# A change to a kernel

A Trainium2 kernel in raw Bass. Each change is traced through the code before it is run; then its result is given, and at the end why.

## The inputs

From the reference program:

~~~python
kernel_name = 'mk_gnn_ffn_d2_gnn_r16_54af93'
~~~

The reference program's inputs, by name, type and shape:

~~~text
x: float32 [3125, 256]
src: int32 [103125]
dst: int32 [103125]
L0_gnn_W: float32 [256, 256]
L0_gnn_attn_l: float32 [8, 32]
L0_gnn_attn_r: float32 [8, 32]
L0_ffn_router_w1: float32 [256, 128]
L0_ffn_router_b1: float32 [128]
L0_ffn_router_w2: float32 [128, 6]
L0_ffn_router_b2: float32 [6]
L0_ffn_expert_w1: float32 [6, 256, 256]
L0_ffn_expert_b1: float32 [6, 256]
L0_ffn_expert_w2: float32 [6, 256, 256]
L0_ffn_expert_b2: float32 [6, 256]
L0_ffn_expert_w3: float32 [6, 256, 256]
L0_ffn_expert_b3: float32 [6, 256]
L1_gnn_W_self: float32 [256, 256]
L1_gnn_W_neigh: float32 [256, 256]
L1_gnn_b: float32 [256]
L1_ffn_gate_w: float32 [256, 16]
L1_ffn_gate_b: float32 [16]
L1_ffn_w1: float32 [16, 256, 512]
L1_ffn_b1: float32 [16, 512]
L1_ffn_w2: float32 [16, 512, 256]
L1_ffn_b2: float32 [16, 256]
L1_ffn_gamma: float32 [256]
L1_ffn_beta: float32 [256]
~~~

## The kernel

This version passes the check below. Parts that the changes do not touch are left out, as marked.

~~~python
from contextlib import ExitStack
import numpy as np
import concourse.bass as bass
from concourse import mybir
# ... lines 5 to 10 stand in the diff
AX_X = mybir.AxisListType.X
N, E, D = 3125, 103125, 256
HEADS, HD = 8, 32
TP, NT = 125, 25
GT = 4
GE = GT * 128
# ... lines 17 to 27 stand in the diff
TT = TH * 128
TM = 40
BT = 5
NB = NT // BT
TOK = BT * TP
CUTS = ((0, 313), (313, 312))
EPS = 1e-5
A1P = 3
# ... lines 36 to 42 stand in the diff
BE = CB * 128
NBT = -(-ETILES // CB)
NC = NBT * CB
BUF = 4
# ... lines 47 to 52 stand in the diff
    shape = list(a.shape)
    shape[axis] = n
    return a.broadcast_to(shape)
def rows(ap, n):
    return ap.partition_broadcast(n)
def open_counts(sp, *sems):
# ... lines 59 to 81 stand in the diff
        sb = lambda name, shape, dt: ctx.enter_context(nc.sbuf_tensor("e_" + name, shape, dt))
        d_rows, s_rows = sb("d_rows", [128, CH, 128], I32), sb("s_rows", [128, CH, 128], I32)
# ... lines 84 to 87 left out
        cmm = sb("cmm", [128, CH * 128, 2], F32)
        span = sb("span", [128, NC], F32)
        bmax = sb("bmax", [128, NBT], F32)
        smax, turns, laps, t1 = [sb(n, [128, 1], F32) for n in ("smax", "turns", "laps", "t1")]
        whole = sb("whole", [128, 1], I32)
# ... lines 93 to 95 left out
        cleared, padded, loaded, floats, turned, stats, stored, spread, pool_c = [
            sem(n) for n in ("cleared", "padded", "loaded", "floats", "turned", "stats", "stored", "spread", "pool_c")]
        ps = s.ps
        full = ETILES - 1
        rest = E - full * 128
        block = ctx.enter_context(nc.Block())
        @block.gpsimd
# ... lines 103 to 109 stand in the diff
            pool.drain()
            nc.gpsimd.affine_select(out=s.ident[:], in_=s.ident[:], compare_op=ALU.not_equal, fill=1.0, base=0,
                                    pattern=[[-1, 128]], channel_multiplier=1).then_inc(pool_c, 1)
            nc.gpsimd.iota(ioti[:], pattern=[[1, 128]], base=0, channel_multiplier=0).then_inc(pool_c, 1)
            nc.gpsimd.iota(parti[:], pattern=[[1, 1]], base=0, channel_multiplier=1).then_inc(pool_c, 1)
        @block.sync
        def _(sp):
            sp.wait_ge(cleared, 4)
            sp.dma_start(s.dpad[0:E], s.dst).then_inc(padded, 16)
            sp.dma_start(s.dpad[E:NG * GE], tail[:]).then_inc(padded, 16)
# ... lines 120 to 130 left out
            with nc.allow_non_contiguous_dma(reason="two numbers per chunk"):
                sp.dma_start(s.cmm.rearrange("(c p) m -> p c m", p=128), ext[:]).then_inc(stored, 16)
            sp.wait_ge(stored, 16)
            sp.dma_start(cmm[:].rearrange("p c m -> p (c m)"), rows(s.cmm.rearrange("c m -> (c m)"), 128)).then_inc(spread, 16)
# ... lines 135 to 137 left out
        def _(dve):
# ... lines 139 to 148 left out
            nc.vector.tensor_copy(smax[:], ext[:, 0, 0:1]).then_inc(stats, 1)
# ... lines 150 to 152 left out
            nc.vector.tensor_scalar(s.nident[:], s.ident[:], -BIG, None, ALU.mult)
            nc.vector.tensor_copy(expand[:], bc(s.ident[:], 2, W8)).then_inc(floats, 1)
# ... lines 155 to 161 stand in the diff
            nc.vector.tensor_copy(s.dcol[:], ps[:, 2:4, :].rearrange("p b c -> p (b c)")[:, 0:CH * 128])
            dve.drain()
            nc.vector.tensor_scalar(s.f0[:].rearrange("p (c a) -> p c a", a=8), ps[:, 4, 0:8 * CH].rearrange("p (a c) -> p c a", a=8),
                                    s.part[:, 1:2], None, ALU.add)
# ... lines 166 to 180 stand in the diff
            dve.drain()
            nc.vector.tensor_reduce(bmax[:], span[:].rearrange("p (b j) -> p b j", j=CB), AX_X, ALU.max)
            dve.drain()
            nc.vector.tensor_tensor(bmax[:], bmax[:], s.bmin[:], ALU.subtract)
            dve.drain()
            nc.vector.tensor_reduce(smax[:], bmax[:], AX_X, ALU.max)
# ... lines 187 to 203 stand in the diff
            pe.wait_ge(floats, 2)
            for k, f in ((0, s_f), (2, d_f)):
# ... lines 206 to 212 left out
            last.then_inc(turned, 1)
def stage_project(nc, s):
    with ExitStack() as ctx:
        sem = lambda name: ctx.enter_context(nc.semaphore("p_" + name))
        sb = lambda name, shape, dt: ctx.enter_context(nc.sbuf_tensor("p_" + name, shape, dt))
# ... lines 218 to 221 left out
        st6, mv = sb("st6", [TP, NT, 6], F32), sb("mv", [TP, NT, 2], F32)
        eps, half, rstd = sb("eps", [TP, NT], F32), sb("half", [TP, NT], F32), sb("rstd", [TP, NT], F32)
# ... lines 224 to 226 left out
        w_in, cleared, moments, scales, xn_ready, turned, xT_ready, summed, row_ready, row_out, nodes_ready = [
            sem(n) for n in ("w_in", "cleared", "moments", "scales", "xn_ready", "turned", "xT_ready", "summed", "row_ready", "row_out", "nodes_ready")]
        ps = s.ps
        block = ctx.enter_context(nc.Block())
# ... lines 231 to 249 left out
        def _(pool):
            nc.gpsimd.memset(blank[:], 0.0).then_inc(cleared, 1)
            nc.gpsimd.memset(row[:, :, RW - 1:RW], 1.0).then_inc(cleared, 1)
            nc.gpsimd.memset(nodes[:, :, 0:HEADS], 0.0)
            nc.gpsimd.memset(nodes[:, :, HEADS:2 * HEADS], -BIG).then_inc(cleared, 1)
            pool.wait_ge(moments, OPEN + 1)
            nc.gpsimd.tensor_tensor(rstd[:], eps[:], half[:], ALU.pow).then_inc(scales, 1)
# ... lines 257 to 280 left out
        def _(pe):
            with pe.Fori(0, NB) as b:
                i = b * BT
                def turn(u):
                    pe.wait_ge(xn_ready, OPEN + i + u + 1)
                    pe.wait_ge(xT_ready, OPEN + i + u + 1 - ago(u))
                    for c in range(2):
                        last = nc.tensor.transpose(ps[:, u % 2, c * 128:c * 128 + TP], xn[:, u, c * 128:(c + 1) * 128], s.ident[0:TP, 0:TP])
                    last.then_inc(turned, 1)
                def multiply(u):
                    pe.wait_ge(xT_ready, OPEN + i + u + 1)
                    pe.wait_ge(row_ready, OPEN + i + u + 1 - ago(u))
                    for c in range(2):
                        last = nc.tensor.matmul(ps[0:TP, 2 + u % 2, 0:RW - 1 + HEADS], xT[u % 2][:, c, :], wide[:, c, :], start=c == 0, stop=c == 1)
                    last.then_inc(summed, 1)
                in_turn(BT, [turn, multiply])
        @block.scalar
        def _(act):
            act.wait_ge(cleared, 3)
            with act.Fori(0, NB) as b:
                i = b * BT
                def take(u):
                    act.wait_ge(turned, OPEN + i + u + 1)
                    act.wait_ge(summed, OPEN + i + u + 1 - ago(u))
                    nc.scalar.copy(xT[u % 2][:], ps[:, u % 2, 0:256].rearrange("p (c n) -> p c n", c=2)[:, :, 0:TP]).then_inc(xT_ready, 1)
                def keep(u):
                    act.wait_ge(summed, OPEN + i + u + 1)
                    nc.scalar.copy(nodes[:, bass.ds(i + u, 1), 0:HEADS].rearrange("p t h -> p (t h)"), ps[0:TP, 2 + u % 2, RW - 1:RW - 1 + HEADS])
                    nc.scalar.copy(row[:, bass.ds(i + u, 1), 0:RW - 1].rearrange("p t d -> p (t d)"), ps[0:TP, 2 + u % 2, 0:RW - 1]).then_inc(row_ready, 1)
                in_turn(BT, [take, keep])
            act.drain()
            nc.scalar.copy(done[:], row[0:1, 0, 0:1]).then_inc(nodes_ready, 1)
def tile_of(buf, t):
    return buf[:, bass.ds(t, 1), :].rearrange("p t d -> p (t d)")
def in_turn(n, steps):
    for turn in range(n + len(steps) - 1):
        for lag, step in enumerate(steps):
            if 0 <= turn - lag < n:
                step(turn - lag)
def ago(u):
    return 2 if u else 1
def ln_moments(nc, dve, x, st6, mv, eps, half):
# ... lines 323 to 326 left out
    for t in range(NT):
        nc.vector.bn_aggr(mv[:, t, :], st6[:, t, :])
    dve.drain()
# ... lines 330 to 353 stand in the diff
    def __init__(self, q, k, u):
        self.q, self.k, self.u = q, k + u // BUF, u % BUF
        self.slot, self.side, self.i = u % BUF, u % 2, k * BUF + u
    def count(self, back=0):
        return self.q * NBT + self.i + OPEN + 1 - back
    def landed(self):
        per_pass = [16 * CB * len(range(u, NBT, BUF)) for u in range(BUF)]
        last = (NBT - 1) % BUF
# ... lines 362 to 374 left out
def stage_flash(nc, s):
    with ExitStack() as ctx:
        sem = lambda name: ctx.enter_context(nc.semaphore("f_" + name))
        sb = lambda name, shape, dt: ctx.enter_context(nc.sbuf_tensor("f_" + name, shape, dt))
        two = lambda name, shape, dt=F32: [sb(f"{name}{p}", shape, dt) for p in range(2)]
        buf = [sb(f"buf{u}", [128, CB, RW], F32) for u in range(BUF)]
        heads = [b[:, :, 0:RW - 1].rearrange("p j (h e) -> p j h e", e=HW) for b in buf]
        oh, ohT, away = two("oh", [128, CB, W128]), two("ohT", [W128, BE]), sb("away", [W128, BE], F32)
# ... lines 383 to 389 left out
        fc, t1, t2 = [sb(n, [128, NC], F32) for n in ("fc", "t1", "t2")]
        drel, crel = sb("drel", [128, NC], F32), sb("crel", [128, NC], F32)
        bfirst, nfirstw, cfirstw = sb("bfirst", [128, NBT], F32), sb("nfirstw", [128, NBT], F32), sb("cfirstw", [128, NBT], F32)
        base = sb("base", [1, NBT], I32)
        turn_at, lap_at, over, one = [sb(n, [128, 1], F32) for n in ("turn_at", "lap_at", "over", "one")]
        gathered = [sem(f"gathered{u}") for u in range(BUF)]
        drow_in, crow_in = [[sem(f"{n}{p}") for p in range(2)] for n in ("drow_in", "crow_in")]
        tops_in, tops_out, st_in, st_out = [sem(n) for n in ("tops_in", "tops_out", "st_in", "st_out")]
        begun, windows, kept, cmask_ready, spread, mx_ready, bmask_ready, folded, top_ready, look_ready, fo_ready = [sem(n) for n in (
            "begun", "windows", "kept", "cmask_ready", "spread", "mx_ready", "bmask_ready", "folded", "top_ready", "look_ready", "fo_ready")]
        left_ready, ohT_ready, looked, arg_ready, ex_ready, oh_ready, msg_ready, summed, merged = [sem(n) for n in (
            "left_ready", "ohT_ready", "looked", "arg_ready", "ex_ready", "oh_ready", "msg_ready", "summed", "merged")]
        ps = s.ps
        wide, wide2 = [ps[:, 2 * z:2 * z + 2, :].rearrange("p b c -> p (b c)").rearrange("p (h e) -> p h e", h=HEADS) for z in range(2)]
        look = [ps[:, 4, 256 * p:256 * p + 256].rearrange("p (j a h) -> p j a h", j=CB, a=2) for p in range(2)]
        acc = [ps[:, 5 + p, 0:RW] for p in range(2)]
        QJ = CB // 4
        block = ctx.enter_context(nc.Block())
# ... lines 408 to 511 left out
                def step(b, nxt, after, later):
                    if nxt:
                        spread_chunks(nxt)
                    look_up(b)
                    if nxt:
                        fold_chunks(nxt)
                    sum_up(b)
# ... lines 519 to 521 left out
            def column(tile, b):
                return tile[:, b.i:b.i + 1] if isinstance(b.i, int) else tile[:, bass.ds(b.i, 1)]
# ... lines 524 to 546 left out
                def step(b, nxt, after, later):
                    if nxt:
                        copy_left(nxt)
                    weigh(b)
                    if nxt:
                        turn_one_hot(nxt)
                        fade(nxt)
                each_batch(act, q, step)
        @block.vector
        def _(dve):
# ... lines 557 to 645 left out
            with dve.Fori(0, rounds(dve, s)) as q:
# ... lines 647 to 653 left out
                def step(b, nxt, after, later):
# ... lines 655 to 663 left out
                    if nxt:
                        batch_tops(nxt)
# ... lines 666 to 685 stand in the diff
        sb = lambda name, shape: ctx.enter_context(nc.sbuf_tensor(prefix + name, shape, F32))
        st6, eps, half = sb("st6", [TP, NT, 6]), sb("eps", [TP, NT]), sb("half", [TP, NT])
        block = ctx.enter_context(nc.Block())
        @block.vector
        def _(dve):
            ln_moments(nc, dve, s.x, st6, s.mv, eps, half)
            nc.vector.memset(st6[:], 0.0).then_inc(moments, 1)
            dve.wait_ge(scales, times)
        @block.gpsimd
        def _(pool):
            pool.wait_ge(moments, times)
            nc.gpsimd.tensor_tensor(s.rstd[:], eps[:], half[:], ALU.pow).then_inc(scales, 1)
def stage_join(nc, s):
    with ExitStack() as ctx:
        sem = lambda name: ctx.enter_context(nc.semaphore("j_" + name))
        sb = lambda name, shape, dt: ctx.enter_context(nc.sbuf_tensor("j_" + name, shape, dt))
        got = [sb(f"got{z}", [TP, BT, RW], F32) for z in range(2)]
        rs, rd = sb("rs", [TP, BT, HEADS], F32), sb("rd", [TP, BT], F32)
        v, low, ev, part = [[sb(f"{n}{z}", [TP, BT, D], F32) for z in range(2)] for n in ("v", "low", "ev", "part")]
        got_in = [sem(f"got_in{z}") for z in range(2)]
        low_ready, exp_ready, read = [sem(n) for n in ("low_ready", "exp_ready", "read")]
        block = ctx.enter_context(nc.Block())
        @block.sync
        def _(sp):
            for b in range(NB):
                if b >= 2:
                    sp.wait_ge(read, b - 1)
                sp.dma_start(got[b % 2][:], s.state[b * TOK:(b + 1) * TOK, :].rearrange("(t p) d -> p t d", p=TP)).then_inc(got_in[b % 2], 16)
        @block.scalar
        def _(act):
            for b in range(NB):
                act.wait_ge(low_ready, b + 1)
                nc.scalar.activation(ev[b % 2][:], low[b % 2][:], ACT.Exp).then_inc(exp_ready, 1)
        @block.vector
        def _(dve):
# ... lines 721 to 723 left out
            for b in range(NB):
# ... lines 725 to 733 left out
                nc.vector.tensor_tensor(v[z][:].rearrange("p j (h e) -> p j h e", e=HD), by_head[:, :, :, 0:HD], bc(rs[:], 3, HD), ALU.mult).then_inc(read, 1)
# ... lines 735 to 737 left out
                dve.drain()
                if b:
# ... lines 740 to 867 stand in the diff
        sb = lambda name, shape, dt: ctx.enter_context(nc.sbuf_tensor("k_" + name, shape, dt))
        w, sums = sb("w", [128, 2, D], F32), [sb(f"sums{z}", [128, 2, TP], F32) for z in range(2)]
        v = sb("v", [TP, BT, D], F32)
        w_in, taken, summed, read = [sem(n) for n in ("w_in", "taken", "summed", "read")]
        ps = s.ps
        block = ctx.enter_context(nc.Block())
        @block.sync
        def _(sp):
            open_counts(sp, taken, summed, read)
            sp.dma_start(w[:], s.ins["L1_gnn_W_neigh"].rearrange("(c k) n -> k c n", k=128)).then_inc(w_in, 16)
        @block.scalar
        def _(act):
            with act.Fori(0, NB) as b:
                for u in range(BT):
                    act.wait_ge(summed, OPEN + b * BT + u + 1 - ago(u))
                    nc.scalar.copy(sums[u % 2][:], s.accT[:, :, bass.ds((b * BT + u) * TP, TP)]).then_inc(taken, 1)
        @block.tensor
        def _(pe):
            pe.wait_ge(w_in, 16)
            with pe.Fori(0, NB) as b:
                for u in range(BT):
                    pe.wait_ge(taken, OPEN + b * BT + u + 1)
                    pe.wait_ge(read, OPEN + b * BT + u + 1 - ago(u))
# ... lines 891 to 907 left out
    def __init__(self, prefix, experts, hidden, out, out_chunks, out_bias):
        self.prefix, self.experts, self.hidden, self.out = prefix, experts, hidden, out
        self.out_chunks, self.out_bias = out_chunks, out_bias
        self.width = sum(n * kc * 128 for _, _, n, kc in hidden) + out_chunks * D
def stage_mixture(nc, s, m, second):
    with ExitStack() as ctx:
        X = m.experts
        sb = lambda name, shape, dt: ctx.enter_context(nc.sbuf_tensor(m.prefix + name, shape, dt))
# ... lines 916 to 920 left out
def route(nc, s, m, second, chosen, w12, pos, expert, tiles):
    X = m.experts
    XP = max(X, 8)
    with ExitStack() as ctx:
        sem = lambda name: ctx.enter_context(nc.semaphore(m.prefix + name))
        sb = lambda name, shape, dt: ctx.enter_context(nc.sbuf_tensor(m.prefix + name, shape, dt))
# ... lines 927 to 933 left out
        both, place, before = sb("both", [TP, NT, X], F32), sb("place", [TP, NT, X], F32), sb("before", [TP, NT + 1, X], F32)
# ... lines 935 to 938 left out
        consts, xn_ready, turned, xT_ready, scored, taken = [sem(n) for n in (
            "consts", "xn_ready", "turned", "xT_ready", "scored", "taken")]
# ... lines 941 to 943 left out
        ps = s.ps
        block = ctx.enter_context(nc.Block())
# ... lines 946 to 1008 left out
            def take(b):
                act.wait_ge(turned, b + 1)
                if b >= 2:
                    act.wait_ge(scored, b - 1)
                nc.scalar.copy(xT[b % 2][:].rearrange("p c (j n) -> p j c n", j=BT),
                               ps[:, 0:BT, 0:256].rearrange("p j (c n) -> p j c n", c=2)[:, :, :, 0:TP]).then_inc(xT_ready, 1)
# ... lines 1015 to 1036 left out
            def keep(b):
                dve.wait_ge(scored, b + 1)
                nc.vector.tensor_copy(score[:, b * BT:(b + 1) * BT, 0:X],
                                      ps[0:TP, 7, 0:BT * 16].rearrange("p (j x) -> p j x", j=BT)[:, :, 0:X]).then_inc(taken, 1)
# ... lines 1041 to 1100 left out
def run_experts(nc, s, m, expert, tiles):
    X, H = m.experts, m.hidden
    L = len(H)
    with ExitStack() as ctx:
        sem = lambda name: ctx.enter_context(nc.semaphore(m.prefix + name))
        sb = lambda name, shape, dt: ctx.enter_context(nc.sbuf_tensor(m.prefix + name, shape, dt))
        slots = lambda name, shape, n=SL: [sb(f"{name}{u}", shape, F32) for u in range(n)]
# ... lines 1108 to 1118 left out
        ps = s.ps
# ... lines 1120 to 1124 left out
        block = ctx.enter_context(nc.Block())
# ... lines 1126 to 1190 left out
                def take(u):
                    act.wait_ge(e_turned, OPEN + i + u + 1)
                    act.wait_ge(hid_sum[0], OPEN + i + u + 1 - 2)
                    nc.scalar.copy(eT[u % 2][:], xT_ps[u % 2]).then_inc(eT_ready, 1)
# ... lines 1195 to 1225 left out
        sem = lambda name: ctx.enter_context(nc.semaphore(m.prefix + name))
        sb = lambda name, shape, dt: ctx.enter_context(nc.sbuf_tensor(m.prefix + name, shape, dt))
# ... lines 1228 to 1236 left out
        block = ctx.enter_context(nc.Block())
# ... lines 1238 to 1300 left out
def stage_experts(nc, s):
# ... lines 1302 to 1305 left out
def stage_experts2(nc, s):
# ... lines 1307 to 1310 left out
def program(nc, ins, out, stages=99):
# ... lines 1312 to 1314 left out
    s.dpad = nc.dram_tensor("dpad", (NG * GE,), I32, kind="Internal").ap()
    s.cmm = nc.dram_tensor("cmm", (CH * 128, 2), F32, kind="Internal").ap()
# ... lines 1317 to 1323 stand in the diff
        sb = lambda name, shape, dt: ctx.enter_context(nc.sbuf_tensor(name, shape, dt))
        s.moments, s.scales, s.x_in, s.slots_out = [ctx.enter_context(nc.semaphore(n)) for n in ("moments", "scales", "x_in", "slots_out")]
        first_free = nc.free_semaphores[0]
# ... lines 1327 to 1337 stand in the diff
        s.mv, s.rstd = sb("mv", [TP, NT, 2], F32), sb("rstd", [TP, NT], F32)
        s.rdeg = sb("rdeg", [TP, NT], F32)
        first_stages = (stage_edges, stage_project, stage_flash, stage_join)
        for n, stage in enumerate(first_stages):
            if n < stages:
                stage(nc, s)
# ... lines 1344 to 1350 stand in the diff
    from concourse.bass_utils import run_bass_kernel_spmd
    nc = bacc.Bacc("TRN2", target_bir_lowering=False, num_devices=1)
# ... lines 1353 to 1361 left out
~~~

## The check

Each version is built for the chip and then run in the instruction-level simulator with its race detector on. The run must end, and the outputs must be finite and agree with the reference within bounds. A version can fail by a data race, a semaphore race, a deadlock, NaN or inf, wrong values, a read of memory that it has not written, or a refusal by the build. The simulator fills memory that was never written with NaN and refuses most reads of bytes that still belong to an earlier tile.

## Change 1, to the kernel above

~~~diff
--- before.py
+++ after.py
@@ -5,6 +5,7 @@
 F32 = mybir.dt.float32
 BF16 = mybir.dt.bfloat16
 I32 = mybir.dt.int32
+I16 = mybir.dt.int16
 U32 = mybir.dt.uint32
 ALU = mybir.AluOpType
 ACT = mybir.ActivationFunctionType
@@ -17,11 +18,8 @@
 SL = 4
 NG = -(-E // (GE * SL)) * SL
 NGS = NG // SL
-NG2 = NG // 2
 ETILES = -(-E // 128)
 CH = 7
-W32, W64 = 32, 64
-NPAD = N + W64
 FTW = D + HEADS
 BIG = 1.0e30
 TH = 2
@@ -36,7 +34,8 @@
 TW = A1P * 2 * HEADS + HEADS
 OPEN = SL
 assert NG % SL == 0 and (2 * N + 16 * (TT - 1)) // TT <= TM and TM % SL == 0 and TP * NT == N and (CH - 1) * 128 < NG * GT <= CH * 128
-W8, W128 = 8, 128
+W8, W16, W128 = 8, 16, 128
+NPAD = N + W128
 HW = HD + 1
 RW = HEADS * HW + 1
 CB = 16
@@ -47,6 +46,12 @@
 BODIES = NBT // BUF
 TAIL = NBT - BODIES * BUF
 NP2 = 27 * TP
+GC, GB = 3, 8
+DB = GC * GB
+NDB = NC // DB
+NGR = NDB * GB
+CELLS = NT * W16
+assert NDB * DB == NC and NDB % 2 == 0 and GB * W16 == 128
 FAR = 8192.0
 def bc(ap, axis, n):
     a = ap.unsqueeze(axis)
@@ -59,23 +64,23 @@
     for sem in sems:
         for one in sem if isinstance(sem, list) else [sem]:
             sp.sem_inc(one, OPEN)
-def floor_div(nc, dve, out, x, width, whole, t):
-    nc.vector.tensor_scalar(out, x, 1.0 / width, None, ALU.mult)
-    dve.drain()
-    nc.vector.tensor_copy(whole, out)
-    dve.drain()
-    nc.vector.tensor_copy(out, whole)
-    dve.drain()
-    nc.vector.scalar_tensor_tensor(out=t, in0=out, scalar=float(width), in1=x, op0=ALU.mult, op1=ALU.is_gt)
-    dve.drain()
-    nc.vector.tensor_tensor(out, out, t, ALU.subtract)
-    dve.drain()
-    nc.vector.tensor_scalar(t, out, float(width), float(width), ALU.mult, ALU.add)
-    dve.drain()
-    nc.vector.tensor_tensor(t, t, x, ALU.is_le)
-    dve.drain()
-    nc.vector.tensor_tensor(out, out, t, ALU.add)
-    dve.drain()
+def floor_div(on, eng, out, x, width, whole, t):
+    on.tensor_scalar(out, x, 1.0 / width, None, ALU.mult)
+    eng.drain()
+    on.tensor_copy(whole, out)
+    eng.drain()
+    on.tensor_copy(out, whole)
+    eng.drain()
+    on.scalar_tensor_tensor(out=t, in0=out, scalar=float(width), in1=x, op0=ALU.mult, op1=ALU.is_gt)
+    eng.drain()
+    on.tensor_tensor(out, out, t, ALU.subtract)
+    eng.drain()
+    on.tensor_scalar(t, out, float(width), float(width), ALU.mult, ALU.add)
+    eng.drain()
+    on.tensor_tensor(t, t, x, ALU.is_le)
+    eng.drain()
+    on.tensor_tensor(out, out, t, ALU.add)
+    eng.drain()
 def stage_edges(nc, s):
     with ExitStack() as ctx:
         sem = lambda name: ctx.enter_context(nc.semaphore("e_" + name))
@@ -103,7 +108,6 @@
         def _(pool):
             nc.gpsimd.memset(tail[:], -1).then_inc(cleared, 1)
             nc.gpsimd.memset(s.zero_rows[:], 0.0).then_inc(cleared, 1)
-            nc.gpsimd.memset(s.tick[:], 0.0)
             nc.gpsimd.memset(s_rows[:, CH - 1, :], 0).then_inc(cleared, 1)
             nc.gpsimd.memset(d_rows[:, CH - 1, :], -1).then_inc(cleared, 1)
             nc.gpsimd.memset(s.ident[:], 0.0)
@@ -155,7 +159,7 @@
             nc.vector.memset(s.ones[:], 1.0)
             dve.drain()
             nc.vector.tensor_scalar(s.niota8[:], s.iota[:, 0:W8], -1.0, None, ALU.mult)
-            floor_div(nc, dve, t1[:], s.part[:, 0:1], W8, whole[:], smax[:])
+            floor_div(nc.vector, dve, t1[:], s.part[:, 0:1], W8, whole[:], smax[:])
             nc.vector.scalar_tensor_tensor(out=s.part[:, 1:2], in0=t1[:], scalar=-float(W8), in1=s.part[:, 0:1], op0=ALU.mult, op1=ALU.add)
             dve.wait_ge(turned, 1)
             nc.vector.tensor_copy(s.scol[:], ps[:, 0:2, :].rearrange("p b c -> p (b c)")[:, 0:CH * 128])
@@ -166,15 +170,13 @@
             dve.wait_ge(spread, 16)
             first, final = cmm[:, 0:NC, 0], cmm[:, 0:NC, 1]
             nc.vector.tensor_copy(s.cmin[:], first)
-            g = s.gmm[:].rearrange("p (g m) -> p g m", m=2)
-            nc.vector.tensor_reduce(g[:, :, 0], cmm[:, 0:NG * GT, 0].rearrange("p (g j) -> p g j", j=GT), AX_X, ALU.min)
-            nc.vector.tensor_reduce(g[:, :, 1], cmm[:, 0:NG * GT, 1].rearrange("p (g j) -> p g j", j=GT), AX_X, ALU.max)
+            nc.vector.tensor_copy(s.cmax[:], final)
             nc.vector.tensor_reduce(s.bmin[:], first.rearrange("p (b j) -> p b j", j=CB), AX_X, ALU.min)
             nc.vector.tensor_tensor(span[:], final, first, ALU.subtract)
             dve.drain()
             nc.vector.tensor_reduce(smax[:], span[:], AX_X, ALU.max)
             dve.drain()
-            floor_div(nc, dve, turns[:], smax[:], W8, whole[:], t1[:])
+            floor_div(nc.vector, dve, turns[:], smax[:], W8, whole[:], t1[:])
             nc.vector.tensor_scalar(span[:], first, FAR / 2, None, ALU.is_lt)
             dve.drain()
             nc.vector.tensor_tensor(span[:], span[:], first, ALU.mult)
@@ -187,17 +189,12 @@
             dve.drain()
             nc.vector.tensor_scalar(smax[:], smax[:], float(W8 - 1), None, ALU.add)
             dve.drain()
-            floor_div(nc, dve, laps[:], smax[:], W128, whole[:], t1[:])
+            floor_div(nc.vector, dve, laps[:], smax[:], W128, whole[:], t1[:])
             nc.vector.tensor_scalar(turns[:], turns[:], 1.0, None, ALU.add)
             nc.vector.tensor_scalar(laps[:], laps[:], 1.0, None, ALU.add)
             dve.drain()
             nc.vector.tensor_scalar(s.lim[:], turns[:], float(W8), None, ALU.mult)
             nc.vector.tensor_tensor(s.rounds[:], turns[:], laps[:], ALU.mult)
-            nc.vector.tensor_tensor(span[:, 0:NG], g[:, :, 1], g[:, :, 0], ALU.subtract)
-            dve.drain()
-            nc.vector.tensor_reduce(smax[:], span[:, 0:NG], AX_X, ALU.max)
-            dve.drain()
-            nc.vector.tensor_copy(s.widest[:], smax[:])
         @block.tensor
         def _(pe):
             pe.wait_ge(pool_c, 3)
@@ -330,24 +327,6 @@
     nc.vector.tensor_scalar(eps[:], mv[:, :, 1], EPS, None, ALU.add)
     nc.vector.memset(half[:], -0.5)
     dve.drain()
-def passes(eng, s, width):
-    return eng.value_load(s.widest[0:1, 0:1], min_val=0, max_val=N - 1) // width + 1
-def gather_rows(nc, pool, s, width, sidx, dest, table, idx_ready, gathered, ticked):
-    with pool.Fori(0, passes(pool, s, width)) as r:
-        with pool.Fori(0, NGS) as k:
-            for p in range(2):
-                pool.wait_ge(idx_ready, OPEN + (r * NGS + k) * 2 + p + 1)
-                nc.gpsimd.tensor_tensor(s.tick[0:1, p:p + 1], s.tick[0:1, 2:3], s.tick[0:1, 3:4], ALU.add).then_inc(ticked, 1)
-                for u in (2 * p, 2 * p + 1):
-                    for j in range(GT):
-                        at = (u - 2 * p) * GT + j
-                        nc.gpsimd.indirect_dma_start(out=dest[u][:, j, :], out_offset=None, in_=table,
-                                                     in_offset=bass.IndirectOffsetOnAxis(ap=sidx[p][:, at:at + 1], axis=0)
-                                                     ).then_inc(gathered[u], 16)
-def put_indices(nc, act, s, sidx, idx_ready, free, ticked, b, k, p):
-    act.wait_ge(ticked, OPEN + b * 2 + p - 1)
-    act.wait_ge(free, OPEN + b * SL + 2 * p + 2 - SL)
-    nc.scalar.copy(sidx[p][:], s.scol[:, bass.ds(k * (SL * GT) + p * 2 * GT, 2 * GT)]).then_inc(idx_ready, 1)
 def rounds(eng, s):
     return eng.value_load(s.rounds[0:1, 0:1], min_val=1, max_val=1 << 14)
 class Batch:
@@ -666,20 +645,6 @@
                     merge(b)
                 each_batch(dve, q, step)
                 next_turn()
-def start_windows(nc, dve, s, first, firstw, col):
-    g = s.gmm[:].rearrange("p (g m) -> p g m", m=2)
-    nc.vector.tensor_copy(first[:], g[:, :, 0])
-    nc.vector.tensor_scalar(firstw[:], g[:, :, 0], s.part[:, col:col + 1], None, ALU.add)
-    dve.drain()
-def next_windows(nc, dve, first, firstw, width):
-    dve.drain()
-    nc.vector.tensor_scalar(first[:], first[:], float(width), None, ALU.add)
-    nc.vector.tensor_scalar(firstw[:], firstw[:], float(width), None, ALU.add)
-    dve.drain()
-def pair_offsets(nc, s, drel, first, k, p):
-    nc.vector.tensor_tensor(drel[:].rearrange("p (g j) -> p g j", g=2),
-                            s.dcol[:, bass.ds(k * (SL * GT) + p * 2 * GT, 2 * GT)].rearrange("p (g j) -> p g j", g=2),
-                            bc(first[:, bass.ds(k * SL + 2 * p, 2)], 2, GT), ALU.subtract)
 def normalise(nc, s, prefix, times):
     with ExitStack() as ctx:
         moments, scales = s.moments, s.scales
@@ -740,128 +705,275 @@
                     finish(b - 1)
             finish(NB - 1)
     normalise(nc, s, "n1_", 1)
+def stage_neighbours(nc, s):
+    with ExitStack() as ctx:
+        sb = lambda name, shape, dt: ctx.enter_context(nc.sbuf_tensor("nb_" + name, shape, dt))
+        s.h = sb("h", [TP, NT, D], F32)
+        s.table = sb("table", [128, CELLS], I16)
+        s.gmin, s.bmin2, s.slot0 = sb("gmin", [128, NGR], F32), sb("bmin2", [128, NDB], F32), sb("slot0", [128, NDB], F32)
+        s.rcol, s.qcol = sb("rcol", [128, NC], F32), sb("qcol", [128, NC], F32)
+        s.lim2, s.rounds2 = sb("lim2", [128, 1], F32), sb("rounds2", [128, 1], I32)
+        stage_share(nc, s)
+        stage_dense(nc, s)
 def stage_share(nc, s):
     with ExitStack() as ctx:
         sem = lambda name: ctx.enter_context(nc.semaphore("s_" + name))
         sb = lambda name, shape, dt: ctx.enter_context(nc.sbuf_tensor("s_" + name, shape, dt))
         w, brow = sb("w", [128, 2, D], F32), sb("brow", [1, D], F32)
-        h, hT = sb("h", [TP, BT, D], F32), [sb(f"hT{z}", [128, 2, TP], F32) for z in range(2)]
-        w_in, h_ready, h_out, h_free, turned, hT_ready, summed, kept = [sem(n) for n in ("w_in", "h_ready", "h_out", "h_free", "turned", "hT_ready", "summed", "kept")]
+        hT = [sb(f"hT{z}", [128, 2, TP], F32) for z in range(2)]
+        t1, t2, whole, cells = sb("t1", [128, NC], F32), sb("t2", [128, NC], F32), sb("whole", [128, NC], I32), sb("cells", [128, CELLS], I32)
+        gmax, reach, mask, gcol = sb("gmax", [128, NGR], F32), sb("reach", [128, NGR], F32), sb("mask", [128, GB], F32), sb("gcol", [128, 1], F32)
+        most, turns, laps, u1 = [sb(n, [128, 1], F32) for n in ("most", "turns", "laps", "u1")]
+        u2 = sb("u2", [128, 1], I32)
+        w_in, h_ready, turned, hT_ready, summed, kept, numbered = [sem(n) for n in ("w_in", "h_ready", "turned", "hT_ready", "summed", "kept", "numbered")]
         ps = s.ps
         block = ctx.enter_context(nc.Block())
         @block.sync
         def _(sp):
-            open_counts(sp, h_ready, h_free, turned, hT_ready, summed, kept)
+            open_counts(sp, h_ready, turned, hT_ready, summed, kept)
             sp.dma_start(w[:], s.ins["L1_gnn_W_self"].rearrange("(c k) n -> k c n", k=128)).then_inc(w_in, 16)
             sp.dma_start(brow[:], rows(s.ins["L1_gnn_b"], 1)).then_inc(w_in, 16)
-            with sp.Fori(0, NB) as b:
-                sp.wait_ge(h_ready, OPEN + b * BT + BT)
-                sp.dma_start(s.htab[bass.ds(b * TOK, TOK), :].rearrange("(t p) d -> p t d", p=TP), h[:]).then_inc(h_out, 16)
-                sp.wait_ge(h_out, 16 * b + 16)
-                sp.sem_inc(h_free, 1)
+        @block.gpsimd
+        def _(pool):
+            nc.gpsimd.memset(s.accT[:], 0.0)
+            nc.gpsimd.iota(cells[:], pattern=[[1, CELLS]], base=1, channel_multiplier=0).then_inc(numbered, 1)
         @block.vector
         def _(dve):
-            with dve.Fori(0, NB) as b:
-                i = b * BT
-                dve.wait_ge(h_free, OPEN + b)
-                for u in range(BT):
-                    dve.wait_ge(turned, OPEN + i + u + 1 - SL)
-                    nc.vector.tensor_scalar(h[:, u, :], tile_of(s.x, i + u), s.mv[:, bass.ds(i + u, 1), 0], s.rstd[:, bass.ds(i + u, 1)],
-                                            ALU.subtract, ALU.mult).then_inc(h_ready, 1)
-                for u in range(BT):
-                    dve.wait_ge(summed, OPEN + i + u + 1)
-                    nc.vector.tensor_copy(tile_of(s.own, i + u), ps[0:TP, 2 + u % 2, 0:D]).then_inc(kept, 1)
+            for t in range(NT):
+                nc.vector.tensor_scalar(s.h[:, t, :], s.x[:, t, :], s.mv[:, t, 0:1], s.rstd[:, t:t + 1], ALU.subtract, ALU.mult).then_inc(h_ready, 1)
+            on = nc.vector
+            by_batch = lambda x: x[:].rearrange("p (b g) -> p b g", g=GB)
+            by_three = lambda x: x[:].rearrange("p (g j) -> p g j", j=GC)
+            dve.wait_ge(numbered, 1)
+            on.tensor_copy(s.table[:], cells[:])
+            on.tensor_copy(t1[:], s.scol[:, 0:NC])
+            on.tensor_reduce(s.gmin[:], by_three(s.cmin), AX_X, ALU.min)
+            on.tensor_reduce(gmax[:], by_three(s.cmax), AX_X, ALU.max)
+            on.tensor_reduce(s.bmin2[:], s.cmin[:].rearrange("p (b j) -> p b j", j=DB), AX_X, ALU.min)
+            dve.drain()
+            on.tensor_tensor(gmax[:], gmax[:], s.gmin[:], ALU.subtract)
+            on.tensor_tensor(by_batch(reach), by_batch(s.gmin), bc(s.bmin2[:], 2, GB), ALU.subtract)
+            dve.drain()
+            on.scalar_tensor_tensor(out=reach[:], in0=s.gmin[:], scalar=FAR / 2, in1=reach[:], op0=ALU.is_lt, op1=ALU.mult)
+            on.tensor_reduce(most[:], gmax[:], AX_X, ALU.max)
+            floor_div(on, dve, s.qcol[:], t1[:], TP, whole[:], t2[:])
+            on.scalar_tensor_tensor(out=s.rcol[:], in0=s.qcol[:], scalar=-float(TP), in1=t1[:], op0=ALU.mult, op1=ALU.add)
+            dve.drain()
+            on.tensor_scalar(s.rcol[:], s.rcol[:], 1.0, None, ALU.add)
+            on.tensor_scalar(s.qcol[:], s.qcol[:], float(W16), 1.0, ALU.mult, ALU.add)
+            floor_div(on, dve, turns[:], most[:], W16, u2[:], u1[:])
+            on.tensor_reduce(most[:], reach[:], AX_X, ALU.max)
+            dve.drain()
+            on.tensor_scalar(most[:], most[:], float(W16 - 1), None, ALU.add)
+            dve.drain()
+            floor_div(on, dve, laps[:], most[:], W128, u2[:], u1[:])
+            on.tensor_scalar(turns[:], turns[:], 1.0, None, ALU.add)
+            on.tensor_scalar(laps[:], laps[:], 1.0, None, ALU.add)
+            dve.drain()
+            on.tensor_scalar(s.lim2[:], turns[:], float(W16), None, ALU.mult)
+            on.tensor_tensor(s.rounds2[:], turns[:], laps[:], ALU.mult)
+            floor_div(on, dve, gcol[:], s.part[:, 0:1], W16, u2[:], u1[:])
+            on.tensor_scalar(mask[:], s.iota[:, 0:GB], gcol[:], None, ALU.is_equal)
+            on.scalar_tensor_tensor(out=most[:], in0=gcol[:], scalar=-float(W16), in1=s.part[:, 0:1], op0=ALU.mult, op1=ALU.add)
+            dve.drain()
+            on.tensor_tensor(by_batch(reach), by_batch(s.gmin), bc(mask[:], 1, NDB), ALU.mult)
+            dve.drain()
+            on.tensor_reduce(s.slot0[:], by_batch(reach), AX_X, ALU.add)
+            dve.drain()
+            on.tensor_scalar(s.slot0[:], s.slot0[:], most[:], None, ALU.add)
         @block.tensor
         def _(pe):
+            def turn(t):
+                pe.wait_ge(h_ready, OPEN + t + 1)
+                pe.wait_ge(hT_ready, OPEN + t + 1 - 2)
+                for c in range(2):
+                    last = nc.tensor.transpose(ps[:, t % 2, c * 128:c * 128 + TP], s.h[:, t, c * 128:(c + 1) * 128], s.ident[0:TP, 0:TP])
+                last.then_inc(turned, 1)
+            def multiply(t):
+                pe.wait_ge(hT_ready, OPEN + t + 1)
+                pe.wait_ge(kept, OPEN + t + 1 - 2)
+                nc.tensor.matmul(ps[0:TP, 2 + t % 2, 0:D], s.ones[0:1, 0:TP], brow[:], start=True, stop=False)
+                for c in range(2):
+                    last = nc.tensor.matmul(ps[0:TP, 2 + t % 2, 0:D], hT[t % 2][:, c, :], w[:, c, :], start=False, stop=c == 1)
+                last.then_inc(summed, 1)
             pe.wait_ge(w_in, 32)
-            with pe.Fori(0, NB) as b:
-                i = b * BT
-                def turn(u):
-                    pe.wait_ge(h_ready, OPEN + i + u + 1)
-                    pe.wait_ge(hT_ready, OPEN + i + u + 1 - ago(u))
-                    for c in range(2):
-                        last = nc.tensor.transpose(ps[:, u % 2, c * 128:c * 128 + TP], h[:, u, c * 128:(c + 1) * 128], s.ident[0:TP, 0:TP])
-                    last.then_inc(turned, 1)
-                def multiply(u):
-                    pe.wait_ge(hT_ready, OPEN + i + u + 1)
-                    pe.wait_ge(kept, OPEN + i + u + 1 - ago(u))
-                    nc.tensor.matmul(ps[0:TP, 2 + u % 2, 0:D], s.ones[0:1, 0:TP], brow[:], start=True, stop=False)
-                    for c in range(2):
-                        last = nc.tensor.matmul(ps[0:TP, 2 + u % 2, 0:D], hT[u % 2][:, c, :], w[:, c, :], start=False, stop=c == 1)
-                    last.then_inc(summed, 1)
-                in_turn(BT, [turn, multiply])
+            in_turn(NT, [turn, multiply])
         @block.scalar
         def _(act):
-            with act.Fori(0, NB) as b:
-                for u in range(BT):
-                    act.wait_ge(turned, OPEN + b * BT + u + 1)
-                    act.wait_ge(summed, OPEN + b * BT + u + 1 - ago(u))
-                    nc.scalar.copy(hT[u % 2][:], ps[:, u % 2, 0:256].rearrange("p (c n) -> p c n", c=2)[:, :, 0:TP]).then_inc(hT_ready, 1)
-def stage_aggregate(nc, s):
+            def take(t):
+                act.wait_ge(turned, OPEN + t + 1)
+                act.wait_ge(summed, OPEN + t + 1 - 2)
+                nc.scalar.copy(hT[t % 2][:], ps[:, t % 2, 0:256].rearrange("p (c n) -> p c n", c=2)[:, :, 0:TP]).then_inc(hT_ready, 1)
+            def keep(t):
+                act.wait_ge(summed, OPEN + t + 1)
+                nc.scalar.copy(s.own[:, t, :], ps[0:TP, 2 + t % 2, 0:D]).then_inc(kept, 1)
+            in_turn(NT, [take, keep])
+class Rank:
+    def __init__(self, q, i, side):
+        self.q, self.i, self.side = q, i, side
+    def back(self, n):
+        return Rank(self.q, self.i - n, (self.side + n) % 2)
+    def batch(self, back=0):
+        return self.q * NDB + self.i + OPEN + 1 - back
+    def group(self, g, back=0):
+        return self.q * NGR + self.i * GB + g + GB + 1 - back
+def by_rank(eng, q, lag, step):
+    first = lag + lag % 2
+    for i in range(first):
+        step(Rank(q, i, i % 2), [i >= n for n in range(lag + 1)])
+    with eng.Fori(0, (NDB - first) // 2) as k:
+        for u in range(2):
+            step(Rank(q, 2 * k + (first + u), u), [True] * (lag + 1))
+    for i in range(NDB, NDB + lag):
+        step(Rank(q, i, i % 2), [i - n < NDB for n in range(lag + 1)])
+def stage_dense(nc, s):
     with ExitStack() as ctx:
         sem = lambda name: ctx.enter_context(nc.semaphore("g_" + name))
         sb = lambda name, shape, dt: ctx.enter_context(nc.sbuf_tensor("g_" + name, shape, dt))
-        two_sb = lambda name, shape, dt: [sb(f"{name}{p}", shape, dt) for p in range(2)]
-        sidx, drel, oh = two_sb("sidx", [128, 2 * GT], I32), two_sb("drel", [128, 2 * GT], F32), two_sb("oh", [128, 2 * GT, W64], F32)
-        hg = [sb(f"hg{u}", [128, GT, D], F32) for u in range(SL)]
-        first, firstw, base = sb("first", [128, NG], F32), sb("firstw", [128, NG], F32), sb("base", [1, NG], I32)
-        gathered = [sem(f"gathered{u}") for u in range(SL)]
-        idx_ready, ticked, oh_ready, summed, added = [sem(n) for n in ("idx_ready", "ticked", "oh_ready", "summed", "added")]
+        two = lambda name, shape, dt=F32: [sb(f"{name}{p}", shape, dt) for p in range(2)]
+        src_hot, cell_hot = sb("src_hot", [128, DB, 128], BF16), sb("cell_hot", [128, DB, CELLS], BF16)
+        counts, agg, slot_hot = two("counts", [TP, NT, 128]), two("agg", [128, D]), two("slot_hot", [128, W128])
+        now = two("now", [128, 2, DB])
+        cell, t1, fc = sb("cell", [128, NC], F32), sb("t1", [128, NC], F32), sb("fc", [128, NGR], F32)
+        bfirst, slot = sb("bfirst", [128, NDB], F32), sb("slot", [128, NDB], F32)
+        base = sb("base", [1, NDB], I32)
+        turn_at, lap_at, over = [sb(n, [128, 1], F32) for n in ("turn_at", "lap_at", "over")]
+        hot_ready, built, laid, summed, taken, slot_ready, folded, added = [sem(n) for n in (
+            "hot_ready", "built", "laid", "summed", "taken", "slot_ready", "folded", "added")]
         ps = s.ps
-        acc = [ps[:, 4 + u, 0:2 * W64].rearrange("p (c w) -> p c w", c=2) for u in range(SL)]
+        cells = [ps[0:TP, z, 0:CELLS] for z in range(4)]
+        acc = [ps[:, 4 + z, 0:D] for z in range(2)]
+        fold = [ps[:, 6 + z, 0:2 * W128].rearrange("p (c w) -> p c w", c=2) for z in range(2)]
         block = ctx.enter_context(nc.Block())
+        rounds2 = lambda eng: eng.value_load(s.rounds2[0:1, 0:1], min_val=1, max_val=1 << 13)
         @block.sync
         def _(sp):
-            open_counts(sp, idx_ready, ticked, oh_ready, summed, added)
-        @block.gpsimd
-        def _(pool):
-            gather_rows(nc, pool, s, W64, sidx, hg, s.htab, idx_ready, gathered, ticked)
+            open_counts(sp, summed, taken, slot_ready, folded, added)
+            for sem in (hot_ready, built, laid):
+                sp.sem_inc(sem, GB)
+        @block.tensor
+        def _(pe):
+            def count(b, g):
+                pe.wait_ge(hot_ready, b.group(g))
+                pe.wait_ge(laid, b.group(g, 4))
+                for j in range(GC):
+                    at = g * GC + j
+                    last = nc.tensor.matmul(cells[g % 4], src_hot[:, at, 0:TP], cell_hot[:, at, :], start=j == 0, stop=j == GC - 1)
+                last.then_inc(built, 1)
+            def multiply(b, parts):
+                if parts[0] == 0:
+                    pe.wait_ge(laid, b.group(GB - 1))
+                    pe.wait_ge(taken, b.batch(2))
+                for t in parts:
+                    last = nc.tensor.matmul(acc[b.side], counts[b.side][:, t, :], s.h[:, t, :], start=t == 0, stop=t == NT - 1)
+                if parts[-1] == NT - 1:
+                    last.then_inc(summed, 1)
+            def fold_slots(b):
+                pe.wait_ge(taken, b.batch())
+                pe.wait_ge(slot_ready, b.batch())
+                pe.wait_ge(added, b.batch(2))
+                for c in range(2):
+                    last = nc.tensor.matmul(fold[b.side][:, c, :], agg[b.side][:, c * 128:(c + 1) * 128], slot_hot[b.side][:], start=True, stop=True)
+                last.then_inc(folded, 1)
+            with pe.Fori(0, rounds2(pe)) as q:
+                def step(b, on):
+                    for g in range(GB):
+                        if on[0]:
+                            count(b, g)
+                        if g and on[1]:
+                            multiply(b.back(1), range((g - 1) * NT // (GB - 1), g * NT // (GB - 1)))
+                        if g == 3 and on[2]:
+                            fold_slots(b.back(2))
+                by_rank(pe, q, 2, step)
         @block.scalar
         def _(act):
-            with act.Fori(0, passes(act, s, W64)) as r:
-                def indices(k, p):
-                    put_indices(nc, act, s, sidx, idx_ready, summed, ticked, r * NGS + k, k, p)
-                indices(0, 0)
-                with act.Fori(0, NGS - 1) as k:
-                    indices(k, 1)
-                    indices(k + 1, 0)
-                indices(NGS - 1, 1)
-        @block.tensor
-        def _(pe):
-            with pe.Fori(0, passes(pe, s, W64)) as r:
-                with pe.Fori(0, NGS) as k:
-                    b = r * NGS + k
-                    for u in range(SL):
-                        pe.wait_ge(oh_ready, OPEN + b * 2 + u // 2 + 1)
-                        pe.wait_ge(added, OPEN + b * SL + u + 1 - SL)
-                        pe.wait_ge(gathered[u], b * (16 * GT) + 16 * GT)
-                        for c in range(2):
-                            for j in range(GT):
-                                last = nc.tensor.matmul(acc[u][:, c, :], hg[u][:, j, c * 128:(c + 1) * 128], oh[u // 2][:, (u % 2) * GT + j, :],
-                                                        start=j == 0, stop=j == GT - 1)
-                        last.then_inc(summed, 1)
+            def lay(b, g):
+                act.wait_ge(built, b.group(g))
+                if g == 0:
+                    act.wait_ge(summed, b.batch(2))
+                nc.scalar.copy(counts[b.side][:, :, g * W16:(g + 1) * W16], cells[g % 4].rearrange("p (t w) -> p t w", w=W16)).then_inc(laid, 1)
+            def take(b):
+                act.wait_ge(summed, b.batch())
+                act.wait_ge(folded, b.batch(2))
+                nc.scalar.copy(agg[b.side][:], acc[b.side]).then_inc(taken, 1)
+            with act.Fori(0, rounds2(act)) as q:
+                def step(b, on):
+                    for g in range(GB):
+                        if on[0]:
+                            lay(b, g)
+                    if on[1]:
+                        take(b.back(1))
+                by_rank(act, q, 1, step)
         @block.vector
         def _(dve):
-            nc.vector.memset(s.accT[:], 0.0)
-            start_windows(nc, dve, s, first, firstw, 0)
-            with dve.Fori(0, passes(dve, s, W64)) as r:
-                nc.vector.tensor_scalar(base[:], first[0:1, :], float(N), None, ALU.min)
-                dve.drain()
-                with dve.Fori(0, NGS) as k:
-                    i = (r * NGS + k) * SL
-                    for p in range(2):
-                        pair_offsets(nc, s, drel[p], first, k, p)
-                    dve.drain()
-                    for p in range(2):
-                        dve.wait_ge(summed, OPEN + i + 2 * p + 2 - SL)
-                        nc.vector.tensor_tensor(oh[p][:], bc(s.iota[:, 0:W64], 1, 2 * GT), bc(drel[p][:], 2, W64), ALU.is_equal).then_inc(oh_ready, 1)
-                    for u in range(SL):
-                        at = dve.value_load(base[0:1, bass.ds(k * SL + u, 1)], min_val=0, max_val=N)
-                        dve.drain()
-                        dve.wait_ge(summed, OPEN + i + u + 1)
-                        w = s.accT[:, :, bass.ds(at, W64)]
-                        nc.vector.tensor_tensor(w, w, acc[u], ALU.add).then_inc(added, 1)
-                next_windows(nc, dve, first, firstw, W64)
+            def column(tile, b, n):
+                return tile[:, b.i * n:b.i * n + n] if isinstance(b.i, int) else tile[:, bass.ds(b.i * n, n)]
+            def set_windows():
+                by_three = lambda x: x[:].rearrange("p (g j) -> p g j", j=GC)
+                nc.vector.tensor_scalar(fc[:], s.gmin[:], turn_at[:], None, ALU.add)
+                nc.vector.tensor_scalar(bfirst[:], s.bmin2[:], lap_at[:], None, ALU.add)
+                nc.vector.tensor_scalar(slot[:], s.slot0[:], turn_at[:], None, ALU.add)
+                dve.drain()
+                nc.vector.tensor_scalar(base[:], bfirst[0:1, :], float(N), None, ALU.min)
+                nc.vector.tensor_tensor(slot[:], slot[:], bfirst[:], ALU.subtract)
+                nc.vector.tensor_tensor(by_three(t1), s.dcol[:, 0:NC].rearrange("p (g j) -> p g j", j=GC), bc(fc[:], 2, GC), ALU.subtract)
+                dve.drain()
+                nc.vector.tensor_scalar(cell[:], t1[:], 0.0, None, ALU.is_ge)
+                dve.drain()
+                nc.vector.scalar_tensor_tensor(out=cell[:], in0=t1[:], scalar=float(W16), in1=cell[:], op0=ALU.is_lt, op1=ALU.mult)
+                nc.vector.tensor_tensor(t1[:], t1[:], s.qcol[:], ALU.add)
+                dve.drain()
+                nc.vector.tensor_tensor(cell[:], cell[:], t1[:], ALU.mult)
+                dve.drain()
+            def next_turn():
+                dve.drain()
+                nc.vector.tensor_scalar(turn_at[:], turn_at[:], float(W16), None, ALU.add)
+                nc.vector.tensor_scalar(lap_at[:], lap_at[:], float(W16), None, ALU.add)
+                dve.drain()
+                nc.vector.tensor_tensor(over[:], turn_at[:], s.lim2[:], ALU.is_ge)
+                dve.drain()
+                nc.vector.scalar_tensor_tensor(out=lap_at[:], in0=over[:], scalar=float(W128), in1=lap_at[:], op0=ALU.mult, op1=ALU.add)
+                nc.vector.tensor_tensor(over[:], over[:], s.lim2[:], ALU.mult)
+                dve.drain()
+                nc.vector.tensor_tensor(turn_at[:], turn_at[:], over[:], ALU.subtract)
+                nc.vector.tensor_tensor(lap_at[:], lap_at[:], over[:], ALU.subtract)
+                dve.drain()
+            def bring(b):
+                nc.vector.tensor_copy(now[b.side][:, 0, :], column(s.rcol, b, DB))
+                nc.vector.tensor_copy(now[b.side][:, 1, :], column(cell, b, DB))
+                dve.drain()
+            def hot(b, g):
+                dve.wait_ge(built, b.group(g, GB))
+                for j in range(GC):
+                    at = g * GC + j
+                    nc.vector.tensor_scalar(src_hot[:, at, :], s.table[:, 0:128], now[b.side][:, 0, at:at + 1], None, ALU.is_equal)
+                    last = nc.vector.tensor_scalar(cell_hot[:, at, :], s.table[:], now[b.side][:, 1, at:at + 1], None, ALU.is_equal)
+                last.then_inc(hot_ready, 1)
+            def slots(b):
+                dve.wait_ge(folded, b.batch(2))
+                nc.vector.tensor_scalar(slot_hot[b.side][:], s.iota[:], column(slot, b, 1), None, ALU.is_equal).then_inc(slot_ready, 1)
+            def add(b):
+                at = dve.value_load(base[0:1, b.i:b.i + 1] if isinstance(b.i, int) else base[0:1, bass.ds(b.i, 1)], min_val=0, max_val=N)
+                dve.wait_ge(folded, b.batch())
+                w = s.accT[:, :, bass.ds(at, W128)]
+                nc.vector.tensor_tensor(w, w, fold[b.side], ALU.add).then_inc(added, 1)
+            nc.vector.memset(turn_at[:], 0.0)
+            nc.vector.memset(lap_at[:], 0.0)
+            dve.drain()
+            with dve.Fori(0, rounds2(dve)) as q:
+                set_windows()
+                def step(b, on):
+                    if on[0]:
+                        bring(b)
+                    if on[2]:
+                        slots(b.back(2))
+                    for g in range(GB):
+                        if on[0]:
+                            hot(b, g)
+                        if g == 4 and on[3]:
+                            add(b.back(3))
+                by_rank(dve, q, 3, step)
+                next_turn()
 def stage_join2(nc, s):
     with ExitStack() as ctx:
         sem = lambda name: ctx.enter_context(nc.semaphore("k_" + name))
@@ -1317,7 +1429,6 @@
     s.ftab = nc.dram_tensor("ftab", (N, RW), F32, kind="Internal").ap()
     s.ntab = nc.dram_tensor("ntab", (NP2, 2 * HEADS), F32, kind="Internal").ap()
     s.state = nc.dram_tensor("state", (NP2, RW), F32, kind="Internal").ap()
-    s.htab = nc.dram_tensor("htab", (N, D), F32, kind="Internal").ap()
     s.xs = nc.dram_tensor("xs", (TM * TT, D), F32, kind="Internal").ap()
     s.ys = nc.dram_tensor("ys", (TM * TT, D), F32, kind="Internal").ap()
     with ExitStack() as ctx:
@@ -1327,11 +1438,10 @@
         s.ps = ctx.enter_context(nc.psum_tensor("ps", [128, 8, 512], F32))
         s.ident, s.nident = sb("ident", [128, 128], F32), sb("nident", [128, 128], BF16)
         s.iota, s.niota8, s.part = sb("iota", [128, 128], F32), sb("niota8", [128, W8], F32), sb("part", [128, 2], F32)
-        s.tick = sb("tick", [1, 4], F32)
         s.zero_rows = sb("zero_rows", [128, D], F32)
         s.ones = sb("ones", [1, 128], F32)
         s.dcol, s.scol = sb("dcol", [128, CH * 128], F32), sb("scol", [128, CH * 128], I32)
-        s.gmm, s.widest = sb("gmm", [128, 2 * NG], F32), sb("widest", [128, 1], I32)
+        s.cmax = sb("cmax", [128, NC], F32)
         s.cmin, s.bmin, s.f0 = sb("cmin", [128, NC], F32), sb("bmin", [128, NBT], F32), sb("f0", [128, 8 * CH], F32)
         s.lim, s.rounds = sb("lim", [128, 1], F32), sb("rounds", [128, 1], I32)
         s.x = sb("x", [TP, NT, D], F32)
@@ -1344,7 +1454,7 @@
         nc.all_engine_barrier(sems_to_clear=range(first_free, nc.free_semaphores[0]))
         s.accT = sb("accT", [128, 2, NPAD], F32)
         s.own = sb("own", [TP, NT, D], F32)
-        for stage in (stage_experts, stage_share, stage_aggregate, stage_join2, stage_experts2):
+        for stage in (stage_experts, stage_neighbours, stage_join2, stage_experts2):
             stage(nc, s)
 def kernel(**inputs):
     import concourse.bacc as bacc
~~~

### Trace

1. Hunks in order.
 - Constants: `I16` added; `NG2`, `W32`, `W64` removed; `W16` added; `NPAD = N + W128`; `GC, GB = 3, 8`, `DB`, `NDB`, `NGR`, `CELLS`.
 - `floor_div` takes the engine namespace. `stage_edges` drops `tick`, `gmm`, `widest` and fills `s.cmax`.
 - `passes`, `gather_rows`, `put_indices` and the window helpers go.
 - `stage_neighbours` holds `h`, `table`, `gmin`, `bmin2`, `slot0`, `rcol`, `qcol`, `lim2`, `rounds2`.
 - `stage_share`: `h` stays in SBUF, ACT writes `s.own`, Pool clears `accT`, DVE prepares tables. PSUM banks 0 to 3.
 - `stage_aggregate` becomes `stage_dense`: banks 0-3 `cells`, 4-5 `acc`, 6-7 `fold`; eight semaphores.
 - `htab` goes; the stage list changes.

2. Sizes. `ETILES` = 806, `NBT` = 51, `NC` = 816. `DB` = 24, so `NDB` = 34, which is even and exact; `NGR` = 272, `CELLS` = 400. A `cells` output is 400 fp32, inside one 512-column bank. `acc` has 256 columns and `fold` 2*128. The assert holds.

3. Space in dense. Printed globals with `accT` (26,024) and `own` (25,600) come to about 94.6 KB. The neighbours tensors add 34,296 bytes. Dense adds 6,144 + 19,200 + 25,600 + 2,048 + 1,024 + 384 + 3,264*2 + 1,088 + 420 = 62,436. The total of about 191,300 bytes is below the 208 KiB the Trainium skill's SBUF page gives. The first stages grow by about 1.6 KB (`cmax` 3,264 against `gmm` 1,632).

4. Is the one-hot arithmetic right? `table` is 1..400. `rcol` = src mod 125 + 1, so `src_hot` column r marks row r. `qcol` = 16*tile + 1 and `t1` = dst minus window start, so `cell` is 1..400 inside and 0 outside, matching no table entry. `"p (t w) -> p t w"` with w=16 agrees. A padding dst of -1 gives a negative `t1`, which `is_ge` 0 zeroes. Values close.

5. Is the fold right? Partition p of batch b gets `slot0` = `gmin` of group p//16 plus p%16. `slot` subtracts `bfirst`; `turn_at` and `lap_at` grow together by 16, so the offset stays fixed over turns, and a lap shifts it by 128. `base` is at most N = 3125, and `bass.ds(at, W128)` ends at 3253 = `NPAD`. In bounds.

6. Share pipeline. `turn(t)` waits for take t-2, `take(t)` for multiply t-2, and `multiply(t)` for keep t-2. At t=0, `hT_ready` needs 3 and holds 4. At t=24, `multiply(24)` needs `kept` 27 = 4 + 23, which keep 22 gives. ACT's `keep(t-1)` follows `take(t)`, and PE's `multiply(t-1)` follows `turn(t)`. No cycle. Banks t%2 and 2 + t%2 are handed over by these same waits.

7. Does opening `h_ready` race? SP adds 4 and DVE now adds 25 with no preceding wait; the removed `h_free` wait used to order the two. PE first does `pe.wait_ge(w_in, 32)`, and those DMAs are issued by SP after `open_counts`, so SP's 4 precede PE's first wait on `h_ready`. From there, 5 + t needs DVE increment t+1 exactly. The data meaning is sound, yet the increments of the two engines are mutually unordered. This stays a possible complaint, not a certain one.

8. Share on DVE. Each `floor_div` ends with a drain. `gcol` is drained before it serves as a scalar, `most` is drained before the last add, and `mask` is drained before the product. `cells` is covered by `numbered`. These close.

9. Dense opening. SP opens `summed, taken, slot_ready, folded, added`, then `hot_ready, built, laid` by 8. DVE's first `hot` waits `built` ≥ 1, which only SP's 8 can supply, after `hot_ready` is opened. PE's first `built` increment needs `laid` ≥ 5, again SP's. The rest hang from those chains.

10. Dense waits at a middle batch b=10. `hot(10,g)` waits `built` for (9,g), so PE has read that single-buffered slice. `count(10,g)` waits `laid` four groups back, freeing bank g%4. `lay(10,0)` waits for multiply 8, so `counts[0]` is free. Parts run 0..2, 3..6, up to 21..24, all 25. `multiply(10)` waits take 8; `fold_slots(10)` waits take 10, slots 10 and add 8; `add(10)` waits fold 10. PE folds 8 in step 10, and DVE adds 7 in step 10 after fold 7 from PE step 9. No cycle. Tail steps 34 and 35 on PE finish multiply 33, fold 32 and fold 33.

11. Same-engine dependence through `accT`. `add` does `nc.vector.tensor_tensor(w, w, fold[b.side], ALU.add)`, with `w` a 128-column window. About 3,072 edges per batch at 33 edges a node move the window by about 93 nodes on average, so neighbouring windows overlap. Each add must therefore see the previous add's write. The removed `add` loop had `dve.drain()` between `value_load` and the wait; the new `add` has none. The Trainium skill's VectorE page says the pipeline flush does not make a same-engine read-after-write safe and that a semaphore is needed.

12. What orders adds in the steady state? At step 10 `add(7)` runs at g=4. Step 11 starts with `bring(11)`, whose last line is `dve.drain()`, before `add(8)`. Ordered there.

13. The tail: `for i in range(NDB, NDB + lag)` gives i = 34, 35, 36 with `on[0]` false. `bring` is skipped under `if on[0]:`, and its drain with it. DVE then issues:
 - step 33: `bring(33)`, ..., `add(30)`, hot groups 5 to 7
 - step 34: `slots(32)`, `add(31)`
 - step 35: `slots(33)`, `add(32)`
 - step 36: `add(33)`.
 No explicit drain stands between adds 30, 31, 32 and 33.

14. Does a semaphore round trip replace it? `add(32)` waits `folded` for 32. PE's `fold_slots(32)` waited `pe.wait_ge(added, b.batch(2))`, which is add 30, not 31. `add(33)` waits fold 33, which waited add 31, not 32. `slots(33)` waits fold 31, which waited add 29. So the immediately preceding add is never waited for. `value_load(base...)` reads other bytes, and the code's old drain beside it suggests it is not itself a fence. Between `add(32)` and `add(33)` not even another vector instruction stands.

15. Do windows 32 and 33 overlap? Sorted destinations put both starts near the end of the 3125 nodes, roughly 93 apart on average, under 128. The read of `w` by `add(33)` then meets bytes `add(32)` writes. Every round passes through this tail.

16. Remaining: `next_turn` and `set_windows` drain before dependent reads. `t1` is read by one instruction and rewritten by the next. `fold` writes two disjoint single-matmul groups in one bank, and nothing accumulates. Users of `gmm` or `W64` in left-out lines cannot be judged.

17. Weighing. Values, bounds, space and cross-engine waits hold. Two ordering gaps remain: the unordered opening of `h_ready`, earlier but benign through `w_in`, and the undrained read-after-write on `accT` in the DVE tail, present every round. The second is the stronger finding, so the forecast is that the race detector reports a data race on `accT`; a semaphore complaint on `h_ready` is the next most likely.

Verdict before the run: it fails with a data race (chance of passing: 30 in 100).

### Result

The version failed with a data race.

~~~text
RaceCondition: Single-core race (core 0)
READ(accT) without proper synchronization with prior op WRITE(accT) which is DVE instruction #3365, but this READ is only synchronized with DVE instructions through #3358.
Prior Instruction I-9035 : DVE TensorTensor out=[dt.float32@accT_set:R[DVE_tmp_9038][[6506, 128], [3253, 2], [1, 128]]] in=[dt.float32@accT_set:R[DVE_tmp_9038][[6506, 128], [3253, 2], [1, 128]], dt.float32@ps_set+3072:[[4096, 128], [1, 256]]] op=AluOpType.add  update:S[g_added]++1
Current Instruction I-9085 : DVE TensorTensor out=[dt.float32@accT_set:R[DVE_tmp_9088][[6506, 128], [3253, 2], [1, 128]]] in=[dt.float32@accT_set:R[DVE_tmp_9088][[6506, 128], [3253, 2], [1, 128]], dt.float32@ps_set+3584:[[4096, 128], [1, 256]]] op=AluOpType.add  update:S[g_added]++1
~~~

## Trying a fix

Steps 13 and 14 found this. ps offsets 3072 and 3584 are `fold` banks 6 and 7, an even batch then an odd one. #3358, seven before #3365, fits the last `hot(33,3)` instruction seen by `fold_slots(31)`: adds 30 and 31. A drain must stand inside each `add`.

~~~diff
--- before.py
+++ after.py
@@ -956,4 +956,5 @@
                 at = dve.value_load(base[0:1, b.i:b.i + 1] if isinstance(b.i, int) else base[0:1, bass.ds(b.i, 1)], min_val=0, max_val=N)
                 dve.wait_ge(folded, b.batch())
+                dve.drain()
                 w = s.accT[:, :, bass.ds(at, W128)]
                 nc.vector.tensor_tensor(w, w, fold[b.side], ALU.add).then_inc(added, 1)
~~~

Every `add` now drains DVE before it reads its window, so adds 30 to 33 see the previous write in every round. The drain waits on DVE alone and changes no count, address or space total, so it brings no deadlock. The run had passed the opening of `h_ready` and most of a round. What stays open is the code after this point, `stage_join2` and `stage_experts2`, and the final values, which the race may have hidden. Chance of passing: 85 in 100.

The patched version passed the check.

The pass confirms that the undrained adds were the fault and that no second one lay behind it in this check. The patch cures the race; the patched version was not run on a chip. While `bring` runs, its own `dve.drain()` already orders neighbouring adds, so the new one is needed only from i = 34 on. A drain in `step` for the case without `on[0]` would be another place. Nothing of the change is given up.

## Why change 1 failed

The deciding rule is the race detector's: on VectorE a same-engine read after write needs synchronization beyond queue order. The Trainium skill's VectorE page agrees that queue order is not enough. Before the change, the `add` loop of `stage_aggregate` had a `dve.drain()` in front of each add.

On a chip the harm is unclear: that page finds one intervening DVE op removes the stale read, and the likely pair has several. Adds 32 and 33 have none, but whether their late elements would be read stale is not run.

The trace in hindsight. The forecast was right. Steps 12 and 13 decided it: the drain lives in `bring`, and `bring` is skipped in the tail. Step 14 closed the semaphore route correctly. It dwelt on adds 32 and 33, while the instruction gap points to 30 and 31, which step 13 also listed.

Step 11 overstates the page in reporting that "a semaphore is needed": the page gives that as the view of AWS's compiler, and measured that a semaphore, one intervening DVE op or strict ordering each removes the stale read. Step 14 was right that `value_load` gives no order here. Step 16 left users of `gmm` and `W64` open, and the patched version, which keeps those left-out lines, settles them by passing.

Step 7's doubt on `h_ready` stands unchanged in the patched version and was not reported. SP's 4 are ordered before PE's first wait through `w_in`, and DVE's later increments come after its first, so the wait cannot pass before that first increment, although SP's and DVE's increments are not ordered with each other.

To carry over. When a software pipeline puts its only drain in a stage that the tail skips, check the last iterations by hand for same-engine reads of bytes that an earlier instruction wrote, such as overlapping accumulations, and follow each wait back to see which earlier write it really covers.
